# A change to a kernel

A Trainium2 kernel in raw Bass. Each change is traced through the code before it is run; then its result is given, and at the end why.

## The inputs

From the reference program:

~~~python
kernel_name = 'mk_adaln_attn_ffn_d1_seqx_r8_685fd6'
~~~

The reference program's inputs, by name, type and shape:

~~~text
x: float32 [128, 32, 256]
cond_2048: float32 [128, 256]
L0_cond_W_ih: float32 [256, 768]
L0_cond_W_hh: float32 [256, 768]
L0_cond_b_ih: float32 [768]
L0_cond_b_hh: float32 [768]
L0_attn_Wq: float32 [256, 256]
L0_attn_bq: float32 [256]
L0_attn_Wk: float32 [256, 256]
L0_attn_bk: float32 [256]
L0_attn_Wv: float32 [256, 256]
L0_attn_bv: float32 [256]
L0_attn_Wo: float32 [256, 256]
L0_attn_bo: float32 [256]
L0_cond2_coupling: float32 [256, 256]
L0_cond2_bias: float32 [256]
L0_ffn_w_gate: float32 [832, 256]
L0_ffn_w_up: float32 [832, 256]
L0_ffn_w_down: float32 [256, 832]
~~~

## The kernel

This version passes the check below. Parts that the changes do not touch are left out, as marked.

~~~python
import math
from contextlib import ExitStack
import concourse.bass as bass
from concourse import mybir
F32 = mybir.dt.float32
BF16 = mybir.dt.bfloat16
FP16 = mybir.dt.float16
F32R = mybir.dt.float32r
ALU = mybir.AluOpType
ACT = mybir.ActivationFunctionType
X = mybir.AxisListType.X
T = 32
B = 128
NI = 832
NK = 7
DT = 0.01
EPSILON = 0.08
ALPHA = 0.7
BETA = 0.8
CLAMP = 20.0
HALF = 1536.0
MAGIC = 12582912.0 + 0x6600
TINY = 1e-5
def bulk_units():
    first = [("gi", 0, m) for m in range(6)]
    at_step = []
    for t in range(T):
        n, i = divmod(t, 2)
        here = [("gi", n + 1, 3 * i + m) for m in range(3)] if n < 15 else []
        here += [("qk", n - 1, 2 * i + m) for m in range(2)] if n > 0 else []
        at_step.append(here)
    last = [("qk", 15, i) for i in range(4)]
    number = {u: i for i, u in enumerate(first + sum(at_step, []) + last)}
    return first, at_step, last, number
def build(nc, xT, condT, wih, whh, bih, bhh, wq, wk, wv, wo, bqkvo, coupT, cbias, wgT, wuT, wdT, out):
    c = DT / 2
    K1 = EPSILON * c
    A = K1 * BETA
    SH = ALPHA / BETA
    n2 = 1 - A + A * A
    n3 = 1 - 2 * A * n2
    U = 3 / K1
# ... lines 43 to 50 left out
    with ExitStack() as ctx:
        def sb(name, shape, dt=F32):
            return ctx.enter_context(nc.sbuf_tensor(name, shape, dt))
        def sem(name):
            return ctx.enter_context(nc.semaphore(name))
        PS = ctx.enter_context(nc.psum_tensor("PS", [128, 8, 512], F32))
        x_s = sb("x_s", [128, 2, T * B])
# ... lines 58 to 60 left out
        cond = sb("cond", [128, 2, B])
# ... lines 62 to 67 left out
        ba = sb("ba", [128, 4, 2])
        cb = sb("cb", [128, 2])
# ... lines 70 to 72 left out
        wsum = sb("wsum", [128, 4])
        wmean = sb("wmean", [128, 4])
        wscale = sb("wscale", [128, 4])
        big = sb("big", [128, 8256])
        kp = lambda d: d.rearrange("(k p) n -> p k n", p=128)
        halves = lambda a: a.rearrange("p (k n) -> p k n", k=2)
        two = lambda a: a.rearrange("p (m n) -> p m n", m=2)
        raw = lambda a: a.bitcast(F32R)
        flat = lambda a: a.rearrange("p k n -> p (k n)")
# ... lines 82 to 91 left out
        w_src = [stages[0][:, 0:2 * NI], stages[1][:, 0:2 * NI], stages[2]]
        w_dst = [flat(wg_q), flat(wu_q), flat(wd_q)]
# ... lines 94 to 102 left out
        PR, PN, PZ = PS[:, 0, 0:256], PS[:, 1, 0:256], PS[:, 2, 0:256]
        cut = lambda at, n: halves(part[:, at:at + n])
        v_hi, v_lo = ([cut(at, 1024), cut(at + 2048, 1024)] for at in (0, 1024))
        wv_hi, wv_lo, wo_hi, wo_lo = cut(5120, 512), cut(5632, 512), cut(8192, 512), cut(8704, 512)
        f_hi, f_lo = ([a] * 7 + [b] for a, b in ((cut(6144, 1024), v_hi[0]), (cut(7168, 1024), v_lo[0])))
        Vs = [big[:, 1024 * r:1024 * (r + 1)].rearrange("p (g n) -> p g n", g=4) for r in range(2)]
        PT = [big[:, 2048 + 2048 * r:4096 + 2048 * r].rearrange("p (u n) -> p u n", u=16) for r in range(2)]
        Sc, Sm, Ee, Pn = (big[:, 6144 + 512 * i:6656 + 512 * i].rearrange("p (u n) -> p u n", u=16)
                          for i in range(4))
        mx, sm, ri = (big[:, 8192 + 16 * i:8208 + 16 * i] for i in range(3))
        banks = PS[:, 0:4, :].rearrange("p g n -> p (g n)").rearrange("p (u n) -> p u n", u=16)
        feats = PS[:, 5:7, :].rearrange("p g n -> p (g n)").rearrange("p (g k n) -> p g k n", g=4, k=2)
        bc = lambda v: v.rearrange("p (u o) -> p u o", o=1).broadcast_to([128, 16, 32])
        quads = [slice(32 * j, 32 * j + 32) for j in range(4)]
        unit = lambda g, hd: (hd % 2) * 8 + g * 2 + hd // 2
        out_bank = lambda i, m: {(6, 1): 0, (7, 0): 1, (7, 1): 3}.get((i, m), 7)
        pos = [0]
        h_all = flat(h_s[:, :, :])
        areas = [h_all[:, 2240:4096], h_all[:, 5888:8192], flat(q_s[:, :, :]), big[:, :]]
        def take(n):
            if pos[0] + n > areas[0].shape[1]:
                areas.pop(0)
                pos[0] = 0
            at = pos[0]
            pos[0] += n
            return areas[0][:, at:at + n]
        coupU = halves(take(512))
        id_q1, id_s2, id_z3 = (take(128) for _ in range(3))
        qn = [take(256) for _ in range(2)]
        pn = [take(256) for _ in range(2)]
# ... lines 133 to 140 left out
        hf = take(NK * 128)
        sm_ = take(64)
        wvec = take(8)
        mag = take(2)
        qiT = halves(take(128).bitcast(BF16))
        hqT = take(NK * 64).bitcast(BF16).rearrange("p (k n) -> p k n", k=NK)
        bfh = lambda bank, a, n: PS[:, bank, a:a + n // 2].bitcast(FP16)
# ... lines 148 to 151 left out
        drive = k_s[:, 0, 1792:3840].rearrange("p (r k n) -> p r k n", r=2, k=2)
        I_at = lambda t: drive[:, t // 4 % 2, :, t % 4 * B:(t % 4 + 1) * B]
        x1n = [k_s[:, 1, 1792 + 256 * r:2048 + 256 * r] for r in range(2)]
        by416 = lambda a: a.rearrange("p (s n) -> p s n", s=2)
        q_at = lambda i, a, n=1: sm_[:, 8 * (i % 4) + a:8 * (i % 4) + a + n]
        h_at = lambda i, a, n=1: sm_[:, 32 + 8 * (i % 4) + a:32 + 8 * (i % 4) + a + n]
        wide = lambda a, n: a.broadcast_to([128, n])
# ... lines 159 to 162 left out
        ld_b, ld_whh, ld_cond, ld_ba, ld_wqk, ld_wv, ld_cb = (
            sem(n) for n in ("ld_b", "ld_whh", "ld_cond", "ld_ba", "ld_wqk", "ld_wv", "ld_cb"))
# ... lines 165 to 174 left out
        s_wv, s_vs0, s_wo, s_zero, s_vhi, s_split = (
            sem(n) for n in ("s_wv", "s_vs0", "s_wo", "s_zero", "s_vhi", "s_split"))
        s_S, s_Vp, s_pv, s_o = sem("s_S"), sem("s_Vp"), sem("s_pv"), sem("s_o")
        s_V, s_sc, s_e, s_fhi = sem("s_V"), sem("s_sc"), sem("s_e"), sem("s_fhi")
        s_mx, s_sm, s_sum, s_ri, s_P, s_PT, s_F, s_add = (
            sem(n) for n in ("s_mx", "s_sm", "s_sum", "s_ri", "s_P", "s_PT", "s_F", "s_add"))
        s_wz, s_abs, s_wsum, s_wmean, s_wrec, s_wup, s_wlow, s_wq, s_wd = (
            sem(n) for n in ("s_wz", "s_abs", "s_wsum", "s_wmean", "s_wrec", "s_wup", "s_wlow", "s_wq", "s_wd"))
        s_q0, s_cb, s_mag, s_cp = sem("s_q0"), sem("s_cb"), sem("s_mag"), sem("s_cp")
        s_x1t, s_x1k, s_dr = sem("s_x1t"), sem("s_x1k"), sem("s_dr")
        s_th, s_sq, s_w, s_ps, s_next, s_seed = (sem(n) for n in ("s_th", "s_sq", "s_w", "s_ps", "s_next", "s_seed"))
# ... lines 186 to 190 left out
        s_red, s_tq, s_s1, s_hN, s_mxh, s_thh, s_s2, s_osc, s_out, s_wvec = (
            sem(n) for n in ("s_red", "s_tq", "s_s1", "s_hN", "s_mxh", "s_thh", "s_s2", "s_osc", "s_out", "s_wvec"))
# ... lines 193 to 196 left out
        def slot_free(e, u):
            if number[u] >= 5:
                kind, a, b = numbered[number[u] - 5]
                if kind == "gi":
                    e.wait_ge(s_gi, 6 * a + b + 1)
                else:
                    e.wait_ge(s_qk, 4 * a + b + 1)
# ... lines 204 to 242 left out
        def tensor(pe):
# ... lines 244 to 310 left out
            def scores(i):
                if i:
                    pe.wait_ge(s_sc, i)
                else:
                    pe.wait_ge(s_qk, 62)
                    pe.wait_ge(s_qka, 2)
                for g in range(4):
                    for hd in range(4):
                        a, kk, at, u = 64 * (hd % 2), hd // 2, (4 * i + g) * 128, unit(g, hd)
                        r = pe.matmul(PS[:, u // 4, u % 4 * 128:(u % 4 + 1) * 128], q_s[a:a + 64, kk, at:at + 128],
                                      k_s[a:a + 64, kk, at:at + 128], start=True, stop=True)
                r.then_inc(s_S, 1)
            def values(i, hf):
# ... lines 324 to 329 left out
                if (i, hf) != (0, 0):
                    pe.wait_ge(s_V, 2 * i + hf)
                for g in (2 * hf, 2 * hf + 1):
                    passes = [(x[:, k, g * 128:(g + 1) * 128], w[:, k, :]) for k in range(2)
# ... lines 334 to 337 left out
                r.then_inc(s_Vp, 1)
            def feats_of(i):
                pe.wait_ge(s_V, 2 * i + 2)
                if i:
                    pe.wait_ge(s_F, i)
                pe.wait_ge(s_PT, i + 1)
                for g in range(4):
                    for hd in range(4):
                        a, off = 64 * (hd % 2), ((g % 2) * 2 + hd // 2) * 128
                        r = pe.matmul(PS[a:a + 64, 5 + g // 2, off:off + 128], Vs[i % 2][:, g, hd * 64:(hd + 1) * 64],
                                      PT[i % 2][:, unit(g, hd), :], start=True, stop=True)
                r.then_inc(s_pv, 1)
            def weight_sum(w):
                pe.wait_ge(s_abs, w + 1)
                pe.matmul(PS[:, 7, w:w + 1], ones[:, :], wsum[:, w:w + 1], start=True, stop=True).then_inc(s_wsum, 1)
            def project(i, m):
                bank, ms = out_bank(i, m), slice(m * 128, (m + 1) * 128)
                if (i, m) == (0, 0):
                    pe.wait_ge(s_wo, 2)
                elif m == 0 and i in (3, 4, 5):
                    pe.wait_ge(s_wmean, i - 2)
                elif bank == 7:
                    pe.wait_ge(s_add, 2 * i + m)
                else:
                    pe.wait_ge(s_sc, 8)
                pe.wait_ge(s_F, i + 1)
                passes = [(w[:, k, ms], x[:, k, :]) for k in range(2)
                          for w, x in ((wo_lo, f_hi[i]), (wo_hi, f_lo[i]), (wo_hi, f_hi[i]))]
                for n, (w, x) in enumerate(passes):
                    r = pe.matmul(PS[:, bank, :], raw(w), raw(x), start=n == 0, stop=n == 5)
                r.then_inc(s_o, 1)
            for i in range(10):
                if i < 8:
# ... lines 371 to 374 left out
                if i >= 2:
                    if i in (5, 6, 7):
                        pe.wait_ge(s_add, 2 * (i - 2))
                        weight_sum(i - 5)
                    project(i - 2, 0)
# ... lines 380 to 385 left out
            def add(m, w, x):
                return pe.matmul(PS[:, m, 0:128], w, x, start=False, stop=True, skip_group_check=True)
            def coupled(slot, scale=None, x=None):
                pe.wait_ge(s_seed, 2 * slot + 1)
                pe.wait_ge(s_th, 2 * slot + 1)
                add(0, coupU[:, 0, 0:128], cm(th, 0))
                pe.wait_ge(s_seed, 2 * slot + 2)
                add(1, coupU[:, 0, 128:256], cm(th, 0))
                pe.wait_ge(s_th, 2 * slot + 2)
                for m in range(2):
                    r = add(m, coupU[:, 1, m * 128:(m + 1) * 128], cm(th, 1))
                    if x is not None:
                        r = add(m, scale, cm(x, m))
                    r.then_inc(s_ps, 1)
            pe.wait_ge(s_cp, 4)
            for t in range(T + 4):
# ... lines 402 to 427 left out
                if 0 <= t - 3 < T:
                    i = t - 3
                    if i:
                        pe.wait_ge(s_osc, i)
                        pe.wait_ge(s_x1k, i)
                    else:
                        pe.wait_ge(s_wd, 2)
                    pe.wait_ge(s_hqT, i + 1)
                    for k in range(NK):
                        r = pe.matmul(po, hqT[0:pk[k], k, :], wd_q[0:pk[k], k, :], start=k == 0, stop=k == NK - 1)
# ... lines 438 to 475 left out
        def scalar(ac):
            def gi_out(u):
                kind, n, m = u
                if n == 0 and m == 0:
                    ac.wait_ge(s_bg, 2)
                ac.wait_ge(s_bulk, number[u] + 1)
                ac.activation(gi[:, n % 2, m, :], bulk_bank(u), ACT.Identity, bias=bg[:, m:m + 1]).then_inc(s_gi, 1)
# ... lines 483 to 510 left out
            def keep_values(i, hf):
                if i >= 2 and hf == 0:
                    ac.wait_ge(s_pv, i - 1)
                ac.wait_ge(s_Vp, 2 * i + hf + 1)
                ac.activation(Vs[i % 2][:, 2 * hf:2 * hf + 2, :].rearrange("p g n -> p (g n)"), PS[:, 4, :],
                              ACT.Copy).then_inc(s_V, 1)
            def keep_scores(i):
                if i:
                    ac.wait_ge(s_sm, i)
                ac.wait_ge(s_S, i + 1)
                for r in quads:
                    o = ac.activation(Sc[r], banks[r, :, r], ACT.Copy, scale=0.5)
                o.then_inc(s_sc, 1)
            def keep_feats(i):
                four = lambda a, kk: a[:, kk, :].rearrange("p (g n) -> p g n", g=4)
                if 0 < i < 7:
                    ac.wait_ge(s_o, 2 * i)
                ac.wait_ge(s_pv, i + 1)
                for kk in range(2):
                    o = ac.activation(raw(four(f_hi[i], kk)), feats[:, :, kk, :], ACT.Identity,
                                      bias=ba[:, 2, kk:kk + 1])
                o.then_inc(s_fhi, 1)
            def weight_abs(w):
                ac.wait_ge(ld_wd if w == 2 else ld_w[w], 32 if w == 2 else 16)
                if w == 1:
                    ac.wait_ge(s_Vp, 8)
                if w == 2:
                    ac.wait_ge(s_wz, 1)
                    ac.wait_ge(s_Vp, 10)
                ac.activation(w_dst[w], w_src[w], ACT.Abs, accum_out=wsum[:, w:w + 1]).then_inc(s_abs, 1)
            for i in range(9):
                if i == 8:
                    keep_feats(7)
                if i < 8:
                    keep_scores(i)
                    keep_values(i, 0)
                    if i:
                        ac.wait_ge(s_P, i)
                    ac.wait_ge(s_sm, i + 1)
                    ac.activation(Ee, Sm, ACT.Exp).then_inc(s_e, 1)
# ... lines 551 to 553 left out
                    if i == 0:
                        ac.wait_ge(ld_wo, 16)
                        ac.activation(raw(wo_hi), wo_s, ACT.Copy).then_inc(s_wo, 1)
                if 1 <= i < 8:
                    keep_feats(i - 1)
            def drive_block(n, k):
                ac.activation(drive[:, n % 2, k, :], x_s[:, k, n * 512:(n + 1) * 512], ACT.Identity,
                              bias=cb[:, k:k + 1], scale=U).then_inc(s_dr, 1)
            def stage(slot):
                s = slot % 4
                src = qn[slot // 4 % 2] if s == 0 else qs[s - 1]
                for m in range(2):
                    if slot == 0:
                        ac.wait_ge(s_q0, 1)
                    elif s == 0:
                        ac.wait_ge(s_q, slot // 2 - 1 + m)
                    else:
                        ac.wait_ge(s_next, 2 * slot - 1 + m)
                    ac.activation(cm(th, m), cm(src, m), ACT.Tanh).then_inc(s_th, 1)
                ac.activation(sqP, src, ACT.Square, scale=math.sqrt(cube[s])).then_inc(s_sq, 1)
            ac.wait_ge(s_cb, 1)
            ac.wait_ge(s_add, 16)
            for k in range(2):
                drive_block(0, k)
            for t in range(T + 4):
                rk = t < T
                if rk:
                    stage(4 * t)
                if 0 <= t - 3 < T:
                    i = t - 3
                    ac.wait_ge(s_s2, i + 1)
                    ac.activation(hf[:, 0:NI], hN[i % 2], ACT.Identity, scale=h_at(i, 4), bias=mag[:, 0:1]).then_inc(s_hf, 1)
                if rk:
                    stage(4 * t + 1)
                if 0 <= t - 1 < T:
                    i = t - 1
                    if i == 0:
                        ac.wait_ge(s_mag, 2)
                    ac.wait_ge(s_s1, i + 1)
                    ac.activation(qf, pq, ACT.Identity, scale=q_at(i, 4), bias=mag[:, 0:1]).then_inc(s_qf, 1)
# ... lines 594 to 616 left out
                if 0 <= t - 1 < T:
                    i = t - 1
                    ac.wait_ge(s_tq, i + 1)
                    ac.wait_ge(s_gate, i + 1)
                    ac.activation(by416(sg), pg, ACT.Silu, scale=q_at(i, 2)).then_inc(s_sg, 1)
                if 0 <= t - 3 < T:
                    i = t - 3
                    if i >= 2:
                        ac.wait_ge(s_st[i % 2], 16 * (i // 2))
                    ac.wait_ge(s_down, i + 1)
                    ac.wait_ge(s_x1t, min(i + 2, T))
                    ac.activation(ob[i % 2], po, ACT.Copy, scale=h_at(i, 2)).then_inc(s_osc, 1)
        def vector(ve):
            ve.wait_ge(ld_b, 32)
            ve.tensor_tensor(bg[:, 0:4], bi[:, 0:4], bh[:, 0:4], ALU.add).then_inc(s_bg, 1)
            ve.tensor_copy(bg[:, 4:6], bi[:, 4:6]).then_inc(s_bg, 1)
            for i in range(3):
                ve.wait_ge(ld_wih[i], 16)
            ve.tensor_copy(raw(wih_hi), wih_s).then_inc(s_wih, 1)
            ve.wait_ge(ld_x0[1], 32)
            ve.tensor_copy(raw(x_hi[1]), x_s[:, :, 256:512]).then_inc(s_x1, 1)
            ve.wait_ge(s_x1, 1)
            ve.tensor_tensor(raw(x_lo[1]), x_s[:, :, 256:512], x_hi[1], ALU.subtract).then_inc(s_x1, 1)
            ve.wait_ge(s_wih, 1)
            ve.tensor_tensor(raw(wih_lo), wih_s, wih_hi, ALU.subtract).then_inc(s_wih, 1)
# ... lines 642 to 645 left out
            def qk_out(u):
                kind, j, i = u
                w, m = divmod(i, 2)
                dst = (q_s, k_s)[w][:, m, :].rearrange("p (b t) -> p t b", t=T)[:, 2 * j:2 * j + 2, :]
                if j == 0 and i == 0:
                    ve.wait_ge(ld_ba, 16)
                ve.wait_ge(s_bulk, number[u] + 1)
                ve.tensor_scalar(dst, bulk_bank(u).rearrange("p (t b) -> p t b", t=2), ba[:, w, m:m + 1], None,
                                 ALU.add).then_inc(s_qk, 1)
# ... lines 655 to 706 left out
            def maximum(i):
                ve.wait_ge(s_sc, i + 1)
                ve.tensor_reduce(mx, Sc, X, ALU.max).then_inc(s_mx, 1)
                if i:
                    ve.wait_ge(s_e, i)
                ve.wait_ge(s_mx, i + 1)
                ve.tensor_tensor(Sm, Sc, bc(mx), ALU.subtract).then_inc(s_sm, 1)
            def normal(i):
                ve.wait_ge(s_e, i + 1)
                ve.tensor_reduce(sm, Ee, X, ALU.add).then_inc(s_sum, 1)
                ve.wait_ge(s_sum, i + 1)
                ve.reciprocal(ri, sm).then_inc(s_ri, 1)
                ve.wait_ge(s_ri, i + 1)
                ve.tensor_tensor(Pn, Ee, bc(ri), ALU.mult).then_inc(s_P, 1)
            def turn(i):
                if i < 2:
                    ve.wait_ge(s_zero, i + 1)
                else:
                    ve.wait_ge(s_pv, i - 1)
                ve.wait_ge(s_P, i + 1)
                for r in quads:
                    o = ve.transpose(PT[i % 2][r, :, r], Pn[r, :, :])
                o.then_inc(s_PT, 1)
            def keep_feats(i):
                four = lambda a, kk: a[:, kk, :].rearrange("p (g n) -> p g n", g=4)
                ve.wait_ge(s_fhi, i + 1)
                for kk in range(2):
                    o = ve.scalar_tensor_tensor(raw(four(f_lo[i], kk)), feats[:, :, kk, :], ba[:, 2, kk:kk + 1],
                                                four(f_hi[i], kk), ALU.add, ALU.subtract)
                o.then_inc(s_F, 1)
            def residual(i, m):
                xd = x_s[:, m, :].rearrange("p (t b) -> p t b", b=B)[:, :, 16 * i:16 * i + 16]
                ve.wait_ge(s_o, 2 * i + m + 1)
                ve.scalar_tensor_tensor(xd, PS[:, out_bank(i, m), :].rearrange("p (b t) -> p t b", t=T),
                                        ba[:, 3, m:m + 1], xd, ALU.add, ALU.add).then_inc(s_add, 1)
            def weight_mean(w):
                ve.wait_ge(s_wsum, w + 1)
                ve.tensor_scalar(wmean[:, w:w + 1], PS[:, 7, w:w + 1], 1.0 / (NI * 256), TINY, ALU.mult,
                                 ALU.max).then_inc(s_wmean, 1)
            def weight_scale(w):
                ve.wait_ge(s_wmean, w + 1)
                ve.reciprocal(wscale[:, w:w + 1], wmean[:, w:w + 1]).then_inc(s_wrec, 1)
                ve.wait_ge(s_wrec, w + 1)
                ve.tensor_scalar(w_dst[w], w_src[w], wscale[:, w:w + 1], 0.5, ALU.mult, ALU.is_gt).then_inc(s_wup, 1)
            def weight_lower(w):
                ve.wait_ge(s_wup, w + 1)
                ve.tensor_scalar(w_src[w], w_src[w], wscale[:, w:w + 1], -0.5, ALU.mult, ALU.is_lt).then_inc(s_wlow, 1)
            def weight_half(at):
                ve.wait_ge(s_wlow, 3)
                ve.tensor_tensor(w_dst[2][:, at:at + 896], w_dst[2][:, at:at + 896], w_src[2][:, at:at + 896],
                                 ALU.subtract).then_inc(s_wd, 1)
            for i in range(10):
                if i == 9:
                    condf = flat(cond[:, :, :])
                    ve.wait_ge(s_split, 7)
                    ve.wait_ge(s_S, 8)
                    ve.tensor_copy(qn[0], condf)
                    ve.tensor_scalar(pn[0], condf, SH, U, ALU.subtract, ALU.mult).then_inc(s_q0, 1)
                    ve.wait_ge(ld_cb, 16)
                    ve.tensor_scalar(cb[:, :], cb[:, :], SH, U, ALU.subtract, ALU.mult).then_inc(s_cb, 1)
                if i == 8:
                    keep_feats(7)
                if i in (5, 6, 7):
                    weight_mean(i - 5)
                if i < 8:
                    maximum(i)
                if i == 1:
                    ve.wait_ge(s_wo, 1)
                    ve.tensor_tensor(raw(wo_lo), wo_s, wo_hi, ALU.subtract).then_inc(s_wo, 1)
                if i >= 2:
                    residual(i - 2, 0)
                if i < 8:
                    normal(i)
                if i >= 2:
                    residual(i - 2, 1)
                if i < 8:
                    turn(i)
                if 1 <= i < 8:
                    keep_feats(i - 1)
                if i == 5:
                    weight_scale(0)
                if i == 6:
                    weight_lower(0)
                if i == 7:
                    weight_scale(1)
                if i == 8:
                    weight_lower(1)
                if i == 3:
                    ve.wait_ge(s_Vp, 8)
                    ve.memset(stages[2][64:128, 1536:1792], 0.0).then_inc(s_wz, 1)
            ve.wait_ge(s_pv, 8)
            ve.memset(mag, MAGIC).then_inc(s_mag, 1)
            ve.memset(hf[:, NI:NK * 128], MAGIC).then_inc(s_mag, 1)
            ve.wait_ge(s_wmean, 3)
            ve.memset(wvec, 1.0 / 127.0).then_inc(s_wvec, 1)
            ve.wait_ge(s_wvec, 1)
            ve.tensor_scalar(wvec[:, 1:3], wmean[:, 0:2], 1.0 / 127.0, None, ALU.mult).then_inc(s_wvec, 1)
            ve.tensor_scalar(wvec[:, 4:5], wmean[:, 2:3], 1.0 / 127.0, None, ALU.mult).then_inc(s_wvec, 1)
            def seed_1(t):
                if t:
                    ve.wait_ge(s_p, t)
                else:
                    ve.wait_ge(s_add, 16)
                ve.wait_ge(s_dr, 2 * (t // 4) + 2)
                for m in range(2):
                    if t:
                        ve.wait_ge(s_next, 8 * t - 1 + m)
                    ve.tensor_tensor(PS[:, m, 0:128], I_at(t)[:, m], cm(pn[t % 2], m), ALU.subtract).then_inc(s_seed, 1)
            def seed_2(t):
                for m in range(2):
                    ve.wait_ge(s_next, 8 * t + 1 + m)
                    ve.scalar_tensor_tensor(PS[:, m, 0:128], cm(pn[t % 2], m), -(1 - A), I_at(t)[:, m], ALU.mult,
                                            ALU.add).then_inc(s_seed, 1)
            def seed_3(t):
                ve.wait_ge(s_W3, t + 1)
                for m in range(2):
                    ve.wait_ge(s_next, 8 * t + 3 + m)
                    ve.scalar_tensor_tensor(PS[:, m, 0:128], cm(qn[t % 2], m), (1 + 2 * A * kap) / (2 * c4), cm(W3, m),
                                            ALU.mult, ALU.add).then_inc(s_seed, 1)
            def seed_4(t):
                ve.wait_ge(s_dq, t + 1)
                ve.wait_ge(s_WZ, t + 1)
                for m in range(2):
                    ve.wait_ge(s_next, 8 * t + 5 + m)
                    ve.scalar_tensor_tensor(PS[:, m, 0:128], cm(dq, m), 1 / c4, cm(WZ, m), ALU.mult,
                                            ALU.add).then_inc(s_seed, 1)
            def cubic(slot, src):
                s = slot % 4
                ve.wait_ge(s_sq, slot + 1)
                ve.scalar_tensor_tensor(w_, sqP, cube[s] * own[s], src, ALU.subtract, ALU.mult).then_inc(s_w, 1)
            def nexts(slot, dst):
                ve.wait_ge(s_w, slot + 1)
                for m in range(2):
                    ve.wait_ge(s_ps, 2 * slot + m + 1)
                    ve.scalar_tensor_tensor(dst(m), PS[:, m, 0:128], of_ps[slot % 4], cm(w_, m), ALU.mult,
                                            ALU.subtract).then_inc(s_next, 1)
            for t in range(T + 4):
                q = qn[t % 2]
                rk = t < T
                def product(i, g):
                    at = slice(g * 416, (g + 1) * 416)
                    ve.scalar_tensor_tensor(hN[i % 2][:, at], pg[:, g], q_at(i, 3), sg[:, at], ALU.mult,
                                            ALU.mult).then_inc(s_hN, 1)
                if rk:
                    seed_1(t)
# ... lines 852 to 857 left out
                if 0 <= t - 1 < T:
                    i = t - 1
                    ve.wait_ge(s_turnq, i + 1)
                    ve.tensor_reduce(q_at(i, 0), pq, X, ALU.max, apply_absolute_value=True).then_inc(s_red, 1)
                if rk:
                    cubic(4 * t, q)
                if 0 <= t - 1 < T:
                    ve.wait_ge(s_red, t)
                    if t == 1:
                        ve.wait_ge(s_wvec, 3)
                    ve.scalar_tensor_tensor(q_at(i, 1, 3), wide(q_at(i, 0), 3), TINY, wvec[:, 0:3], ALU.max,
                                            ALU.mult).then_inc(s_tq, 1)
                if rk:
                    nexts(4 * t, lambda m: cm(qs[0], m))
# ... lines 872 to 874 left out
                    ve.wait_ge(s_tq, t)
                    ve.reciprocal(q_at(t - 1, 4), q_at(t - 1, 1)).then_inc(s_s1, 1)
                if t == 0:
                    weight_scale(2)
                if t < T - 1:
                    ve.wait_ge(s_t1, t + 1)
                    ve.wait_ge(s_next, 8 * t + 2)
                    ve.scalar_tensor_tensor(t2, t1, horner[1], qs[0], ALU.mult, ALU.add).then_inc(s_t2, 1)
                if 0 <= t - 2 < T:
                    product(t - 2, 1)
# ... lines 885 to 887 left out
                if rk:
                    seed_3(t)
                if t == 0:
                    weight_lower(2)
                if 0 <= t - 2 < T:
                    i = t - 2
                    ve.wait_ge(s_hN, 2 * i + 2)
                    ve.tensor_reduce(h_at(i, 0), hN[i % 2], X, ALU.max, apply_absolute_value=True).then_inc(s_mxh, 1)
                if rk:
                    cubic(4 * t + 2, qs[1])
                if 0 <= t - 2 < T:
                    ve.wait_ge(s_mxh, i + 1)
                    ve.scalar_tensor_tensor(h_at(i, 1, 2), wide(h_at(i, 0), 2), TINY, wvec[:, 3:5], ALU.max,
                                            ALU.mult).then_inc(s_thh, 1)
                if rk:
                    nexts(4 * t + 2, lambda m: cm(qs[2], m))
                if rk:
                    seed_4(t)
                if t == 0:
                    weight_half(0)
                if t < T - 1:
                    ve.wait_ge(s_t2, t + 1)
                    ve.wait_ge(s_next, 8 * t + 4)
                    ve.scalar_tensor_tensor(t3, t2, horner[2], qs[1], ALU.mult, ALU.add).then_inc(s_t3, 1)
                if 0 <= t - 2 < T:
                    ve.wait_ge(s_thh, i + 1)
                    ve.reciprocal(h_at(i, 4), h_at(i, 1)).then_inc(s_s2, 1)
                if t < T - 1:
                    ve.wait_ge(s_t3, t + 1)
                    ve.wait_ge(s_next, 8 * t + 6)
                    ve.scalar_tensor_tensor(t4, t3, horner[3], qs[2], ALU.mult, ALU.add).then_inc(s_t4, 1)
                if rk:
                    cubic(4 * t + 3, qs[2])
                    nexts(4 * t + 3, lambda m: PS[:, m, 128:256])
                    for m in range(2):
                        ve.wait_ge(s_next, 8 * t + 7 + m)
                        ve.tensor_scalar(cm(qn[(t + 1) % 2], m), PS[:, m, 128:256], CLAMP, -CLAMP, ALU.min,
                                         ALU.max).then_inc(s_q, 1)
                if t == 0:
                    weight_half(896)
        def gpsimd(po_):
            po_.memset(ones[:, :], 1.0).then_inc(s_const, 1)
            po_.memset(ident[:, :], 0.0).then_inc(s_const, 1)
# ... lines 931 to 954 left out
            for i in range(9):
                if i < 7:
                    src, hi, lo = h_s[:, :, (i + 1) * 512:(i + 2) * 512], v_hi[(i + 1) % 2], v_lo[(i + 1) % 2]
                    if i:
                        po_.wait_ge(s_Vp, 2 * i)
                    po_.tensor_copy(raw(hi), src).then_inc(s_vhi, 1)
                    if i == 0:
                        po_.wait_ge(s_bulk, number[last[-1]] + 1)
                    po_.wait_ge(s_vhi, i + 1)
                    po_.tensor_tensor(raw(lo), src, hi, ALU.subtract).then_inc(s_split, 1)
                if i == 6:
                    po_.wait_ge(s_wlow, 1)
                    po_.tensor_tensor(w_dst[0], w_dst[0], w_src[0], ALU.subtract).then_inc(s_wq, 1)
                if i == 8:
                    po_.wait_ge(ld_coup, 16)
                    po_.wait_ge(s_Vp, 16)
                    po_.tensor_scalar(coupU, coup, U, 0.0, ALU.mult, ALU.add).then_inc(s_cp, 1)
                    for dst, f in ((id_q1, (1 - kap) / c4), (id_s2, -kap / c4), (id_z3, (2 - 2 * kap) / c4)):
                        po_.tensor_scalar(dst, ident[:, :], f, 0.0, ALU.mult, ALU.add).then_inc(s_cp, 1)
                    po_.wait_ge(s_wlow, 2)
                    po_.tensor_tensor(w_dst[1], w_dst[1], w_src[1], ALU.subtract).then_inc(s_wq, 1)
            for t in range(T + 4):
                p, q = pn[t % 2], qn[t % 2]
                if t < T:
                    if t:
                        po_.wait_ge(s_p, t)
                    else:
                        po_.wait_ge(s_q0, 1)
                    if t < T - 1:
                        po_.tensor_scalar(v1, p, horner[0], 0.0, ALU.mult, ALU.add).then_inc(s_v1, 1)
                    po_.tensor_scalar(u3, p, -n2, 0.0, ALU.mult, ALU.add).then_inc(s_u3, 1)
                    po_.wait_ge(s_seed, 8 * t + 2)
                    if t < T - 1:
                        if t:
                            po_.wait_ge(s_q, 2 * t)
                        po_.wait_ge(s_v1, t + 1)
                        po_.tensor_tensor(t1, v1, q, ALU.add).then_inc(s_t1, 1)
                    po_.tensor_scalar(uz, p, -n3, 0.0, ALU.mult, ALU.add).then_inc(s_uz, 1)
                    if t < T - 1:
                        po_.wait_ge(s_t2, t + 1)
                    else:
                        po_.wait_ge(s_seed, 8 * t + 4)
                    po_.wait_ge(s_dr, 2 * (t // 4) + 2)
                    po_.wait_ge(s_u3, t + 1)
                    po_.tensor_tensor(two(W3), two(u3), I_at(t), ALU.add).then_inc(s_W3, 1)
                    po_.tensor_tensor(dq, qs[0], q, ALU.subtract).then_inc(s_dq, 1)
                    po_.wait_ge(s_seed, 8 * t + 6)
                    po_.wait_ge(s_uz, t + 1)
                    po_.tensor_tensor(two(WZ), two(uz), I_at(t), ALU.add).then_inc(s_WZ, 1)
                if 0 <= t - 4 < T:
                    i = t - 4
# ... lines 1006 to 1018 left out
def kernel(x, cond_2048, L0_cond_W_ih, L0_cond_W_hh, L0_cond_b_ih, L0_cond_b_hh, L0_attn_Wq, L0_attn_bq,
# ... lines 1020 to 1025 left out
    def cols(b):
        return np.asarray(b).reshape(-1, 128).T
# ... lines 1028 to 1040 left out
    args = [nc.dram_tensor(k, v.shape, mb.dt.from_np(v.dtype), kind="ExternalInput").ap() for k, v in arrays.items()]
    out = nc.dram_tensor("out", (128, 32, 256), mb.dt.float32, kind="ExternalOutput").ap()
# ... lines 1043 to 1046 left out
~~~

## The check

Each version is built for the chip and then run in the instruction-level simulator with its race detector on. The run must end, and the outputs must be finite and agree with the reference within bounds. A version can fail by a data race, a semaphore race, a deadlock, NaN or inf, wrong values, a read of memory that it has not written, or a refusal by the build. The simulator fills memory that was never written with NaN and refuses most reads of bytes that still belong to an earlier tile. The race detector takes semaphore waits and drains, with what follows from them, as order. Queue order serves between TensorE's matmuls and transposes, except in the row-tile case below; on another engine it does not order a compute instruction's write after an earlier compute instruction's read, whatever the distance. It also counts as data races, when nothing orders them, two engines on one PSUM bank and 32-partition quadrant, reads included; two matmuls from different row tiles of one tiling mode into one bank and quadrant; and two Pool instructions in which different Q7 cores both read or both write the same 16 partitions, the cores being counted from each operand's start partition. A wait on an engine's compute instruction covers its earlier compute instructions. Most reads of SBUF or PSUM bytes last written under another tensor's name are refused, padding included.

## Change 1, to the kernel above

~~~diff
--- before.py
+++ after.py
@@ -73,6 +73,7 @@
         wsum = sb("wsum", [128, 4])
         wmean = sb("wmean", [128, 4])
         wscale = sb("wscale", [128, 4])
+        mag = sb("mag", [128, 2])
         big = sb("big", [128, 8256])
         kp = lambda d: d.rearrange("(k p) n -> p k n", p=128)
         halves = lambda a: a.rearrange("p (k n) -> p k n", k=2)
@@ -111,11 +112,12 @@
                           for i in range(4))
         mx, sm, ri = (big[:, 8192 + 16 * i:8208 + 16 * i] for i in range(3))
         banks = PS[:, 0:4, :].rearrange("p g n -> p (g n)").rearrange("p (u n) -> p u n", u=16)
-        feats = PS[:, 5:7, :].rearrange("p g n -> p (g n)").rearrange("p (g k n) -> p g k n", g=4, k=2)
+        feats_in = lambda a: PS[:, a:a + 2, :].rearrange("p g n -> p (g n)").rearrange("p (g k n) -> p g k n", g=4, k=2)
+        feats = [feats_in(5)] * 7 + [feats_in(3)]
         bc = lambda v: v.rearrange("p (u o) -> p u o", o=1).broadcast_to([128, 16, 32])
         quads = [slice(32 * j, 32 * j + 32) for j in range(4)]
         unit = lambda g, hd: (hd % 2) * 8 + g * 2 + hd // 2
-        out_bank = lambda i, m: {(6, 1): 0, (7, 0): 1, (7, 1): 3}.get((i, m), 7)
+        out_bank = lambda i, m: {(5, 1): 2, (6, 1): 0, (7, 0): 1, (7, 1): 2}.get((i, m), 7)
         pos = [0]
         h_all = flat(h_s[:, :, :])
         areas = [h_all[:, 2240:4096], h_all[:, 5888:8192], flat(q_s[:, :, :]), big[:, :]]
@@ -141,7 +143,6 @@
         hf = take(NK * 128)
         sm_ = take(64)
         wvec = take(8)
-        mag = take(2)
         qiT = halves(take(128).bitcast(BF16))
         hqT = take(NK * 64).bitcast(BF16).rearrange("p (k n) -> p k n", k=NK)
         bfh = lambda bank, a, n: PS[:, bank, a:a + n // 2].bitcast(FP16)
@@ -152,6 +153,7 @@
         drive = k_s[:, 0, 1792:3840].rearrange("p (r k n) -> p r k n", r=2, k=2)
         I_at = lambda t: drive[:, t // 4 % 2, :, t % 4 * B:(t % 4 + 1) * B]
         x1n = [k_s[:, 1, 1792 + 256 * r:2048 + 256 * r] for r in range(2)]
+        drive_done = lambda t: 2 * (t // 4) + 4 if t else 2
         by416 = lambda a: a.rearrange("p (s n) -> p s n", s=2)
         q_at = lambda i, a, n=1: sm_[:, 8 * (i % 4) + a:8 * (i % 4) + a + n]
         h_at = lambda i, a, n=1: sm_[:, 32 + 8 * (i % 4) + a:32 + 8 * (i % 4) + a + n]
@@ -178,8 +180,8 @@
         s_V, s_sc, s_e, s_fhi = sem("s_V"), sem("s_sc"), sem("s_e"), sem("s_fhi")
         s_mx, s_sm, s_sum, s_ri, s_P, s_PT, s_F, s_add = (
             sem(n) for n in ("s_mx", "s_sm", "s_sum", "s_ri", "s_P", "s_PT", "s_F", "s_add"))
-        s_wz, s_abs, s_wsum, s_wmean, s_wrec, s_wup, s_wlow, s_wq, s_wd = (
-            sem(n) for n in ("s_wz", "s_abs", "s_wsum", "s_wmean", "s_wrec", "s_wup", "s_wlow", "s_wq", "s_wd"))
+        s_wz, s_abs, s_wsum, s_wmean, s_wrec, s_wrnd, s_wtop, s_wq, s_wd = (
+            sem(n) for n in ("s_wz", "s_abs", "s_wsum", "s_wmean", "s_wrec", "s_wrnd", "s_wtop", "s_wq", "s_wd"))
         s_q0, s_cb, s_mag, s_cp = sem("s_q0"), sem("s_cb"), sem("s_mag"), sem("s_cp")
         s_x1t, s_x1k, s_dr = sem("s_x1t"), sem("s_x1k"), sem("s_dr")
         s_th, s_sq, s_w, s_ps, s_next, s_seed = (sem(n) for n in ("s_th", "s_sq", "s_w", "s_ps", "s_next", "s_seed"))
@@ -338,13 +340,15 @@
                 r.then_inc(s_Vp, 1)
             def feats_of(i):
                 pe.wait_ge(s_V, 2 * i + 2)
-                if i:
-                    pe.wait_ge(s_F, i)
+                if i == 7:
+                    pe.wait_ge(s_sc, 8)
+                elif i:
+                    pe.wait_ge(s_F, 2 * i)
                 pe.wait_ge(s_PT, i + 1)
                 for g in range(4):
                     for hd in range(4):
-                        a, off = 64 * (hd % 2), ((g % 2) * 2 + hd // 2) * 128
-                        r = pe.matmul(PS[a:a + 64, 5 + g // 2, off:off + 128], Vs[i % 2][:, g, hd * 64:(hd + 1) * 64],
+                        a = 64 * (hd % 2)
+                        r = pe.matmul(feats[i][a:a + 64, g, hd // 2], Vs[i % 2][:, g, hd * 64:(hd + 1) * 64],
                                       PT[i % 2][:, unit(g, hd), :], start=True, stop=True)
                 r.then_inc(s_pv, 1)
             def weight_sum(w):
@@ -356,15 +360,19 @@
                     pe.wait_ge(s_wo, 2)
                 elif m == 0 and i in (3, 4, 5):
                     pe.wait_ge(s_wmean, i - 2)
+                elif (i, m) == (6, 0):
+                    pe.wait_ge(s_add, 11)
+                elif (i, m) == (7, 1):
+                    pe.wait_ge(s_add, 12)
                 elif bank == 7:
                     pe.wait_ge(s_add, 2 * i + m)
                 else:
                     pe.wait_ge(s_sc, 8)
-                pe.wait_ge(s_F, i + 1)
-                passes = [(w[:, k, ms], x[:, k, :]) for k in range(2)
-                          for w, x in ((wo_lo, f_hi[i]), (wo_hi, f_lo[i]), (wo_hi, f_hi[i]))]
-                for n, (w, x) in enumerate(passes):
-                    r = pe.matmul(PS[:, bank, :], raw(w), raw(x), start=n == 0, stop=n == 5)
+                for k in range(2):
+                    pe.wait_ge(s_F, 2 * i + k + 1)
+                    passes = [(w[:, k, ms], x[:, k, :]) for w, x in ((wo_lo, f_hi[i]), (wo_hi, f_lo[i]), (wo_hi, f_hi[i]))]
+                    for n, (w, x) in enumerate(passes):
+                        r = pe.matmul(PS[:, bank, :], raw(w), raw(x), start=k == 0 and n == 0, stop=k == 1 and n == 2)
                 r.then_inc(s_o, 1)
             for i in range(10):
                 if i < 8:
@@ -431,7 +439,7 @@
                         pe.wait_ge(s_osc, i)
                         pe.wait_ge(s_x1k, i)
                     else:
-                        pe.wait_ge(s_wd, 2)
+                        pe.wait_ge(s_wd, 1)
                     pe.wait_ge(s_hqT, i + 1)
                     for k in range(NK):
                         r = pe.matmul(po, hqT[0:pk[k], k, :], wd_q[0:pk[k], k, :], start=k == 0, stop=k == NK - 1)
@@ -527,9 +535,8 @@
                     ac.wait_ge(s_o, 2 * i)
                 ac.wait_ge(s_pv, i + 1)
                 for kk in range(2):
-                    o = ac.activation(raw(four(f_hi[i], kk)), feats[:, :, kk, :], ACT.Identity,
-                                      bias=ba[:, 2, kk:kk + 1])
-                o.then_inc(s_fhi, 1)
+                    ac.activation(raw(four(f_hi[i], kk)), feats[i][:, :, kk, :], ACT.Identity,
+                                  bias=ba[:, 2, kk:kk + 1]).then_inc(s_fhi, 1)
             def weight_abs(w):
                 ac.wait_ge(ld_wd if w == 2 else ld_w[w], 32 if w == 2 else 16)
                 if w == 1:
@@ -538,12 +545,20 @@
                     ac.wait_ge(s_wz, 1)
                     ac.wait_ge(s_Vp, 10)
                 ac.activation(w_dst[w], w_src[w], ACT.Abs, accum_out=wsum[:, w:w + 1]).then_inc(s_abs, 1)
+            def weight_round(w):
+                if w == 0:
+                    ac.wait_ge(s_mag, 1)
+                ac.wait_ge(s_wrec, w + 1)
+                ac.activation(w_src[w], w_src[w], ACT.Identity, scale=wscale[:, w:w + 1],
+                              bias=mag[:, 0:1]).then_inc(s_wrnd, 1)
             for i in range(9):
                 if i == 8:
                     keep_feats(7)
                 if i < 8:
                     keep_scores(i)
                     keep_values(i, 0)
+                    if i in (5, 6):
+                        weight_round(i - 5)
                     if i:
                         ac.wait_ge(s_P, i)
                     ac.wait_ge(s_sm, i + 1)
@@ -556,8 +571,8 @@
                         ac.activation(raw(wo_hi), wo_s, ACT.Copy).then_inc(s_wo, 1)
                 if 1 <= i < 8:
                     keep_feats(i - 1)
-            def drive_block(n, k):
-                ac.activation(drive[:, n % 2, k, :], x_s[:, k, n * 512:(n + 1) * 512], ACT.Identity,
+            def drive_block(n, k, a=0, b=512):
+                ac.activation(drive[:, n % 2, k, a:b], x_s[:, k, n * 512 + a:n * 512 + b], ACT.Identity,
                               bias=cb[:, k:k + 1], scale=U).then_inc(s_dr, 1)
             def stage(slot):
                 s = slot % 4
@@ -570,15 +585,21 @@
                     else:
                         ac.wait_ge(s_next, 2 * slot - 1 + m)
                     ac.activation(cm(th, m), cm(src, m), ACT.Tanh).then_inc(s_th, 1)
+                if slot == 0:
+                    ac.wait_ge(s_F, 16)
                 ac.activation(sqP, src, ACT.Square, scale=math.sqrt(cube[s])).then_inc(s_sq, 1)
-            ac.wait_ge(s_cb, 1)
-            ac.wait_ge(s_add, 16)
-            for k in range(2):
-                drive_block(0, k)
             for t in range(T + 4):
                 rk = t < T
                 if rk:
                     stage(4 * t)
+                if t == 0:
+                    weight_round(2)
+                    ac.wait_ge(s_cb, 1)
+                    ac.wait_ge(s_add, 16)
+                    for k in range(2):
+                        drive_block(0, k, 0, 128)
+                    for k in range(2):
+                        drive_block(0, k, 128, 512)
                 if 0 <= t - 3 < T:
                     i = t - 3
                     ac.wait_ge(s_s2, i + 1)
@@ -627,6 +648,7 @@
                     ac.wait_ge(s_x1t, min(i + 2, T))
                     ac.activation(ob[i % 2], po, ACT.Copy, scale=h_at(i, 2)).then_inc(s_osc, 1)
         def vector(ve):
+            ve.memset(mag[:, :], MAGIC).then_inc(s_mag, 1)
             ve.wait_ge(ld_b, 32)
             ve.tensor_tensor(bg[:, 0:4], bi[:, 0:4], bh[:, 0:4], ALU.add).then_inc(s_bg, 1)
             ve.tensor_copy(bg[:, 4:6], bi[:, 4:6]).then_inc(s_bg, 1)
@@ -729,11 +751,10 @@
                 o.then_inc(s_PT, 1)
             def keep_feats(i):
                 four = lambda a, kk: a[:, kk, :].rearrange("p (g n) -> p g n", g=4)
-                ve.wait_ge(s_fhi, i + 1)
                 for kk in range(2):
-                    o = ve.scalar_tensor_tensor(raw(four(f_lo[i], kk)), feats[:, :, kk, :], ba[:, 2, kk:kk + 1],
-                                                four(f_hi[i], kk), ALU.add, ALU.subtract)
-                o.then_inc(s_F, 1)
+                    ve.wait_ge(s_fhi, 2 * i + kk + 1)
+                    ve.scalar_tensor_tensor(raw(four(f_lo[i], kk)), feats[i][:, :, kk, :], ba[:, 2, kk:kk + 1],
+                                            four(f_hi[i], kk), ALU.add, ALU.subtract).then_inc(s_F, 1)
             def residual(i, m):
                 xd = x_s[:, m, :].rearrange("p (t b) -> p t b", b=B)[:, :, 16 * i:16 * i + 16]
                 ve.wait_ge(s_o, 2 * i + m + 1)
@@ -746,68 +767,61 @@
             def weight_scale(w):
                 ve.wait_ge(s_wmean, w + 1)
                 ve.reciprocal(wscale[:, w:w + 1], wmean[:, w:w + 1]).then_inc(s_wrec, 1)
-                ve.wait_ge(s_wrec, w + 1)
-                ve.tensor_scalar(w_dst[w], w_src[w], wscale[:, w:w + 1], 0.5, ALU.mult, ALU.is_gt).then_inc(s_wup, 1)
-            def weight_lower(w):
-                ve.wait_ge(s_wup, w + 1)
-                ve.tensor_scalar(w_src[w], w_src[w], wscale[:, w:w + 1], -0.5, ALU.mult, ALU.is_lt).then_inc(s_wlow, 1)
-            def weight_half(at):
-                ve.wait_ge(s_wlow, 3)
-                ve.tensor_tensor(w_dst[2][:, at:at + 896], w_dst[2][:, at:at + 896], w_src[2][:, at:at + 896],
-                                 ALU.subtract).then_inc(s_wd, 1)
-            for i in range(10):
-                if i == 9:
-                    condf = flat(cond[:, :, :])
-                    ve.wait_ge(s_split, 7)
-                    ve.wait_ge(s_S, 8)
-                    ve.tensor_copy(qn[0], condf)
-                    ve.tensor_scalar(pn[0], condf, SH, U, ALU.subtract, ALU.mult).then_inc(s_q0, 1)
-                    ve.wait_ge(ld_cb, 16)
-                    ve.tensor_scalar(cb[:, :], cb[:, :], SH, U, ALU.subtract, ALU.mult).then_inc(s_cb, 1)
-                if i == 8:
-                    keep_feats(7)
-                if i in (5, 6, 7):
+            def weight_top(w):
+                ve.wait_ge(s_wrnd, w + 1)
+                ve.tensor_scalar(w_dst[w], w_src[w], MAGIC, 1.0, ALU.subtract, ALU.min).then_inc(s_wtop, 1)
+            def weight_quant(w):
+                ve.wait_ge(s_wtop, w + 1)
+                ve.tensor_scalar(w_dst[w], w_dst[w], -1.0, None, ALU.max).then_inc(s_wd if w == 2 else s_wq, 1)
+            def start_values():
+                condf = flat(cond[:, :, :])
+                ve.wait_ge(s_split, 7)
+                ve.wait_ge(s_S, 8)
+                ve.tensor_copy(qn[0], condf)
+                ve.tensor_scalar(pn[0], condf, SH, U, ALU.subtract, ALU.mult).then_inc(s_q0, 1)
+                ve.wait_ge(ld_cb, 16)
+                ve.tensor_scalar(cb[:, :], cb[:, :], SH, U, ALU.subtract, ALU.mult).then_inc(s_cb, 1)
+                ve.memset(hf[:, NI:NK * 128], MAGIC).then_inc(s_mag, 1)
+                ve.memset(wvec, 1.0 / 127.0).then_inc(s_wvec, 1)
+                ve.wait_ge(s_wvec, 1)
+                ve.tensor_scalar(wvec[:, 1:3], wmean[:, 0:2], 1.0 / 127.0, None, ALU.mult).then_inc(s_wvec, 1)
+                ve.tensor_scalar(wvec[:, 4:5], wmean[:, 2:3], 1.0 / 127.0, None, ALU.mult).then_inc(s_wvec, 1)
+            for i in range(8):
+                if i >= 5:
                     weight_mean(i - 5)
-                if i < 8:
-                    maximum(i)
+                    weight_scale(i - 5)
+                maximum(i)
                 if i == 1:
                     ve.wait_ge(s_wo, 1)
                     ve.tensor_tensor(raw(wo_lo), wo_s, wo_hi, ALU.subtract).then_inc(s_wo, 1)
-                if i >= 2:
+                if 2 <= i < 7:
                     residual(i - 2, 0)
-                if i < 8:
-                    normal(i)
-                if i >= 2:
+                normal(i)
+                if 2 <= i < 7:
                     residual(i - 2, 1)
-                if i < 8:
-                    turn(i)
-                if 1 <= i < 8:
+                turn(i)
+                if i >= 1:
                     keep_feats(i - 1)
-                if i == 5:
-                    weight_scale(0)
-                if i == 6:
-                    weight_lower(0)
-                if i == 7:
-                    weight_scale(1)
-                if i == 8:
-                    weight_lower(1)
                 if i == 3:
                     ve.wait_ge(s_Vp, 8)
                     ve.memset(stages[2][64:128, 1536:1792], 0.0).then_inc(s_wz, 1)
-            ve.wait_ge(s_pv, 8)
-            ve.memset(mag, MAGIC).then_inc(s_mag, 1)
-            ve.memset(hf[:, NI:NK * 128], MAGIC).then_inc(s_mag, 1)
-            ve.wait_ge(s_wmean, 3)
-            ve.memset(wvec, 1.0 / 127.0).then_inc(s_wvec, 1)
-            ve.wait_ge(s_wvec, 1)
-            ve.tensor_scalar(wvec[:, 1:3], wmean[:, 0:2], 1.0 / 127.0, None, ALU.mult).then_inc(s_wvec, 1)
-            ve.tensor_scalar(wvec[:, 4:5], wmean[:, 2:3], 1.0 / 127.0, None, ALU.mult).then_inc(s_wvec, 1)
+                if i == 6:
+                    weight_top(0)
+                    weight_quant(0)
+            residual(5, 0)
+            residual(5, 1)
+            start_values()
+            weight_top(1)
+            weight_quant(1)
+            keep_feats(7)
+            residual(6, 0)
+            residual(6, 1)
             def seed_1(t):
                 if t:
                     ve.wait_ge(s_p, t)
                 else:
                     ve.wait_ge(s_add, 16)
-                ve.wait_ge(s_dr, 2 * (t // 4) + 2)
+                ve.wait_ge(s_dr, drive_done(t))
                 for m in range(2):
                     if t:
                         ve.wait_ge(s_next, 8 * t - 1 + m)
@@ -840,6 +854,9 @@
                     ve.wait_ge(s_ps, 2 * slot + m + 1)
                     ve.scalar_tensor_tensor(dst(m), PS[:, m, 0:128], of_ps[slot % 4], cm(w_, m), ALU.mult,
                                             ALU.subtract).then_inc(s_next, 1)
+            cubic(0, qn[0])
+            residual(7, 0)
+            residual(7, 1)
             for t in range(T + 4):
                 q = qn[t % 2]
                 rk = t < T
@@ -859,7 +876,7 @@
                     i = t - 1
                     ve.wait_ge(s_turnq, i + 1)
                     ve.tensor_reduce(q_at(i, 0), pq, X, ALU.max, apply_absolute_value=True).then_inc(s_red, 1)
-                if rk:
+                if 0 < t < T:
                     cubic(4 * t, q)
                 if 0 <= t - 1 < T:
                     ve.wait_ge(s_red, t)
@@ -875,7 +892,7 @@
                     ve.wait_ge(s_tq, t)
                     ve.reciprocal(q_at(t - 1, 4), q_at(t - 1, 1)).then_inc(s_s1, 1)
                 if t == 0:
-                    weight_scale(2)
+                    weight_top(2)
                 if t < T - 1:
                     ve.wait_ge(s_t1, t + 1)
                     ve.wait_ge(s_next, 8 * t + 2)
@@ -888,7 +905,7 @@
                 if rk:
                     seed_3(t)
                 if t == 0:
-                    weight_lower(2)
+                    weight_quant(2)
                 if 0 <= t - 2 < T:
                     i = t - 2
                     ve.wait_ge(s_hN, 2 * i + 2)
@@ -903,8 +920,6 @@
                     nexts(4 * t + 2, lambda m: cm(qs[2], m))
                 if rk:
                     seed_4(t)
-                if t == 0:
-                    weight_half(0)
                 if t < T - 1:
                     ve.wait_ge(s_t2, t + 1)
                     ve.wait_ge(s_next, 8 * t + 4)
@@ -923,8 +938,6 @@
                         ve.wait_ge(s_next, 8 * t + 7 + m)
                         ve.tensor_scalar(cm(qn[(t + 1) % 2], m), PS[:, m, 128:256], CLAMP, -CLAMP, ALU.min,
                                          ALU.max).then_inc(s_q, 1)
-                if t == 0:
-                    weight_half(896)
         def gpsimd(po_):
             po_.memset(ones[:, :], 1.0).then_inc(s_const, 1)
             po_.memset(ident[:, :], 0.0).then_inc(s_const, 1)
@@ -962,17 +975,12 @@
                         po_.wait_ge(s_bulk, number[last[-1]] + 1)
                     po_.wait_ge(s_vhi, i + 1)
                     po_.tensor_tensor(raw(lo), src, hi, ALU.subtract).then_inc(s_split, 1)
-                if i == 6:
-                    po_.wait_ge(s_wlow, 1)
-                    po_.tensor_tensor(w_dst[0], w_dst[0], w_src[0], ALU.subtract).then_inc(s_wq, 1)
                 if i == 8:
                     po_.wait_ge(ld_coup, 16)
                     po_.wait_ge(s_Vp, 16)
                     po_.tensor_scalar(coupU, coup, U, 0.0, ALU.mult, ALU.add).then_inc(s_cp, 1)
                     for dst, f in ((id_q1, (1 - kap) / c4), (id_s2, -kap / c4), (id_z3, (2 - 2 * kap) / c4)):
                         po_.tensor_scalar(dst, ident[:, :], f, 0.0, ALU.mult, ALU.add).then_inc(s_cp, 1)
-                    po_.wait_ge(s_wlow, 2)
-                    po_.tensor_tensor(w_dst[1], w_dst[1], w_src[1], ALU.subtract).then_inc(s_wq, 1)
             for t in range(T + 4):
                 p, q = pn[t % 2], qn[t % 2]
                 if t < T:
@@ -994,7 +1002,7 @@
                         po_.wait_ge(s_t2, t + 1)
                     else:
                         po_.wait_ge(s_seed, 8 * t + 4)
-                    po_.wait_ge(s_dr, 2 * (t // 4) + 2)
+                    po_.wait_ge(s_dr, drive_done(t))
                     po_.wait_ge(s_u3, t + 1)
                     po_.tensor_tensor(two(W3), two(u3), I_at(t), ALU.add).then_inc(s_W3, 1)
                     po_.tensor_tensor(dq, qs[0], q, ALU.subtract).then_inc(s_dq, 1)
~~~

### Trace

1. Hunks, in order.
- `mag` becomes its own SBUF tensor [128, 2]; `mag = take(2)` goes, so `qiT` and `hqT` move 2 columns down in the arena.
- `feats` becomes a list: banks 5-6 for i<7, banks 3-4 for i=7. `out_bank` gains (5,1)→2 and moves (7,1)→2.
- `drive_done(t)` is 2 at t=0, else 2*(t//4)+4. Semaphores `s_wrnd`, `s_wtop` replace `s_wup`, `s_wlow`.
- PE `feats_of` and `project`: new waits on `s_sc`, `s_F`, `s_add`; the down matmul waits on `s_wd` 1.
- ACT `keep_feats` increments `s_fhi` per kk; new `weight_round`; `drive_block` is split and moved into t=0; `stage(0)` waits on `s_F` 16.
- DVE: early `mag` memset; `keep_feats` waits per kk; new `weight_top`, `weight_quant`, `start_values`; the loop is reordered; `cubic(0)` and `residual(7, ·)` sit before the t loop.
- Pool: the weight subtracts go; the `s_dr` wait uses `drive_done`.

2. `keep_feats` on the two engines: can ACT and DVE read one PSUM bank at once?
- `feats_in(5)` flattens banks 5-6 to 1024 columns and splits them as g=4, k=2, n=128. The column is g*256 + kk*128, so g=0,1 lie in bank 5 and g=2,3 in bank 6.
- `feats[i][:, :, kk, :]` takes all four g. Both kk therefore read both banks on all 128 partitions: kk=0 reads columns 0-127 and 256-383 of each bank, and kk=1 reads 128-255 and 384-511.
- ACT at i=0: the kk=0 activation brings `s_fhi` to 1, and the kk=1 activation brings it to 2.
- DVE at i=0, kk=0: `ve.wait_ge(s_fhi, 2 * i + kk + 1)` waits for 1. It then reads banks 5-6 in `scalar_tensor_tensor`.
- The wait for 1 covers only ACT's kk=0 read. ACT's kk=1 read of the same banks has no wait in front of it. DVE's kk=0 read does not wait for it either.
- Could an earlier DVE wait cover it? Before `keep_feats(0)` at loop i=1, DVE has waited on `s_sc` 2 and `s_e` 2. ACT issues those increments in its iteration 1, ahead of `keep_feats(0)`, which ends that iteration. They do not reach the kk=1 read.
- The old code incremented `s_fhi` once, on the kk=1 activation, so DVE began after both reads.
- The Trainium skill, page "PSUM — Partial Sum Buffer", states that a ScalarE read and a VectorE read on one bank and quadrant collide even at disjoint columns. The check counts that pair as a data race.
- The gap repeats at i=3 (wait for 7 while ACT's eighth increment is pending) and at i=7 in banks 3-4 (wait for 15). No schedule supplies the missing order.

3. `s_F` counts: DVE now gives 2 per i, 16 in all. `feats_of(i)` waits for 2i, which is both DVE reads of i-1. DVE's kk=1 read follows `s_fhi` 2i, so ACT's reads are covered too. `project` waits for 2i+k+1 before reading `f_hi[i][:, k]` and `f_lo[i][:, k]`. These counts agree.

4. `feats_of(7)` into banks 3-4. Bank 3 held scores, and `pe.wait_ge(s_sc, 8)` covers the last `keep_scores`. Bank 4 held values, and `pe.wait_ge(s_V, 16)` covers the last `keep_values`. The address `feats[i][a:a + 64, g, hd // 2]` equals the old bank 5+g//2 with offset ((g%2)*2+hd//2)*128.

5. `project` banks near the end.
- (5,0) uses bank 7 after `s_wmean` 3.
- (5,1) uses bank 2 after `s_sc` 8.
- (6,0) uses bank 7 after `s_add` 11, which is `residual(5, 0)`, the last reader of bank 7.
- (6,1) uses bank 0, and (7,0) uses bank 1, each after `s_sc` 8.
- (7,1) uses bank 2 after `s_add` 12, which is `residual(5, 1)`.
- DVE issues the residuals in the order (5,0), (5,1), (6,0), (6,1), (7,0), (7,1), so `s_add` reaches 11 to 16 as these waits assume.
- `weight_sum(2)` waits on `s_add` 10, given by `residual(4, 1)` in DVE iteration 6.

6. Is there a cycle through `weight_round`? At ACT i=5 it waits on `s_wrec` 1. DVE gives that at the head of iteration 5, after `s_wsum` 1. PE issues `weight_sum(0)` after `s_add` 6, from DVE iteration 4, and after `s_abs` 1. The placement of `weight_abs` and the PE order of scores and values within an iteration are left out. The printed waits lead back only to earlier iterations, so they form no cycle.

7. Is there a cycle in the tail? `cubic(0)` waits on `s_sq` 1. ACT's square waits on `s_q0` 1 and `s_F` 16, and DVE issues both before `cubic(0)`. `drive_block` waits on `s_add` 16, which comes from `residual(7, 1)` after `cubic(0)`. ACT reaches that wait only after the square, so the chain resolves. `s_dr` is 2 after the 0:128 pieces and 4 after the rest. `drive_done(0)`=2 suffices for `I_at(0)`, and `drive_done(1)`=4 covers columns 128-511. The later blocks are offset by 2, giving `drive_done(4)`=6.

8. `mag` is written by DVE's first instruction, and `weight_round(0)` waits on `s_mag` 1. The `hf` memset gives the second increment, which matches `ac.wait_ge(s_mag, 2)`. `s_wq` reaches 2 and `s_wd` reaches 1, both from `weight_quant`.

9. Rounding values. MAGIC = 12582912 + 26112 lies in [2^23, 2^24), where fp32 spacing is 1. Adding it rounds w*scale to an integer. Subtracting it, then min 1 and max -1, gives the ternary values that the ±0.5 thresholds gave.

10. The removed `ve.wait_ge(s_pv, 8)` stood before the `hf` and `wvec` memsets. If those land in `big`, they could overlap `Vs` or `PT`, which `feats_of(7)` reads. The takes at lines 133-140 are left out, so their position cannot be formed. In `start_values` the read of `wmean[:, 2:3]` is covered by the `s_wmean` 3 wait in `weight_scale(2)`. This possible fault lies after iteration 7.

11. Weighing. The unordered ACT and DVE reads of banks 5-6 in step 2 exist on every schedule and first arise at `keep_feats(0)`, in iteration 1. The open point of step 10 comes later, is only possible, and would be a race as well. The build should accept the kernel, and the run should stop with a PSUM bank conflict reported as a data race.

Verdict before the run: it fails with a data race (chance of passing: 5 in 100).

### Result

The version failed with a data race.

~~~text
PsumBankConflict: PSUM bank conflict (core 0): DVE READ(PS) and the earlier Activation READ(PS) both use PSUM bank 5, partitions 0-31, and nothing orders them: the earlier instruction is Activation instruction #277 and engine DVE is only synchronized with Activation instructions through #276.
Prior Instruction I-5472 : ACT Activation out=[dt.float32r@part_set+6656:[[9216, 128], [1, 512]]] in=[dt.float32@PS_set+2688:[[4096, 128], [256, 4], [1, 128]], dt.float32@ba_set+5:[[8, 128], [1, 1]], 1, 0] func=ActivationFunctionType.Identity  update:S[s_fhi]++1
Current Instruction I-7689 : DVE TensorScalarPtr wait:S[s_fhi]>=1 out=[dt.float32r@part_set+7168:[[9216, 128], [1, 512]]] in=[dt.float32@PS_set+2560:[[4096, 128], [256, 4], [1, 128]], dt.float32@ba_set+4:[[8, 128], [1, 1]], dt.float32@part_set+6144:[[9216, 128], [1, 512]]] op0=AluOpType.add reverse0=False op1=AluOpType.subtract reverse1=False apply_transpose=False is_tensor_scalar_addr=False is_scalar_tensor_tensor=True is_tensor_tensor_scan=False negate_second_output=False  update:S[s_F]++1
~~~

## Trying a fix

Step 2 found it: DVE I-7689 starts on `s_fhi` 1 (column 2560, kk=0), after Activation #276, while I-5472, #277, still reads kk=1 (column 2688). Both use bank 5. Giving each kk its own bank keeps the per-half handoff; waiting for both would undo it.

~~~diff
--- before.py
+++ after.py
@@ -113,5 +113,5 @@
         mx, sm, ri = (big[:, 8192 + 16 * i:8208 + 16 * i] for i in range(3))
         banks = PS[:, 0:4, :].rearrange("p g n -> p (g n)").rearrange("p (u n) -> p u n", u=16)
-        feats_in = lambda a: PS[:, a:a + 2, :].rearrange("p g n -> p (g n)").rearrange("p (g k n) -> p g k n", g=4, k=2)
+        feats_in = lambda a: PS[:, a:a + 2, :].rearrange("p g n -> p (g n)").rearrange("p (k g n) -> p g k n", g=4, k=2)
         feats = [feats_in(5)] * 7 + [feats_in(3)]
         bc = lambda v: v.rearrange("p (u o) -> p u o", o=1).broadcast_to([128, 16, 32])
~~~

Each kk now fills one bank of 4*128 columns: 5 and 6, or 3 and 4 for i=7. DVE's wait for 2*i+kk+1 therefore covers ACT's only read of the bank it enters. `feats_of` writes through the same view, so values stay paired, and its `s_F` wait covers both banks. The count of no semaphore changes. The risk is a fault hidden behind this one: the tail's memory reuse after the removed `s_pv` wait, or left-out lines. Chance of passing: 80 in 100.

The patched version passed the check.

The pass confirms that the patched version is race-free in the simulator; it was not run on a chip. The patch cures the fault and gives up nothing: the handoff per kk stays, with no order added. The forecast's "its `s_F` wait covers both banks" holds for 0 < i < 7 only: `feats_of(7)` waits on `pe.wait_ge(s_sc, 8)` for bank 3 and on `s_V` 16 for bank 4.

## Why change 1 failed

The deciding rule comes from the check and from the Trainium skill, page "PSUM — Partial Sum Buffer": two engines on one bank and quadrant collide, read against read and at disjoint columns included. Before the change, `o.then_inc(s_fhi, 1)` stood on the last activation only, so DVE began after both ACT reads. A chip would be harmed: the page reports a collision error and wrong read data when such reads overlap.

The trace in hindsight. Step 2 decided it and holds. The last sentence of step 4 holds for i<7 only: in the failing version the bank at i=7 is 3+g//2. Steps 6, 7 (later `drive_block` offsets) and 10 rested on left-out lines. The patched version leaves the removal of `ve.wait_ge(s_pv, 8)` as it is, and the checker raised nothing over step 10's possible overlap; the same pass shows no deadlock for steps 6 and 7 in the simulator.

To carry over. When one semaphore increment after a group of PSUM reads is split into one per piece so that a second engine starts early, work out which banks each piece touches. Pieces that the two engines may access with no order between them must lie in different banks or quadrants; disjoint columns of one bank still collide between ScalarE and VectorE.
